# A change to a kernel

A Trainium2 kernel in raw Bass. Each change is traced through the code before it is run; then its result is given, and at the end why.

## The inputs

The reference program's inputs, by name, type and shape:

~~~text
x: float32 [1024, 512]
src: int32 [33792]
dst: int32 [33792]
edge_attr_128: float32 [33792, 128]
L0_gnn_weight: float32 [512, 512]
L0_gnn_bias: float32 [512]
L1_gnn_W1: float32 [512, 640]
L1_gnn_b1: float32 [512]
L1_gnn_W2: float32 [512, 512]
L1_gnn_b2: float32 [512]
L1_gnn_W_ih: float32 [1536, 512]
L1_gnn_W_hh: float32 [1536, 512]
L1_gnn_b_ih: float32 [1536]
L1_gnn_b_hh: float32 [1536]
L1_gnn_gamma: float32 [512]
L1_gnn_beta: float32 [512]
L1_gnn_run_mean: float32 [512]
L1_gnn_run_var: float32 [512]
L2_gnn_W: float32 [512, 1536]
L3_gnn_wc: float32 [512, 512]
L3_gnn_wn: float32 [512, 512]
L3_gnn_bias: float32 [512]
~~~

## The kernel

This version passes the check below. Parts that the changes do not touch are left out, as marked.

~~~python
from contextlib import ExitStack
import concourse.bass as bass
from concourse import mybir
ALU = mybir.AluOpType
ACT = mybir.ActivationFunctionType
F32 = mybir.dt.float32
F32R = mybir.dt.float32r
F16 = mybir.dt.float16
BF16 = mybir.dt.bfloat16
I32 = mybir.dt.int32
U16 = mybir.dt.uint16
AX_X = mybir.AxisListType.X
P = 128
KB = 256
EPS = 1e-5
FAR = 30000.0
BIG = 1.0e30
TINY = 1.0e-30
def gnn_kernel(nc, x, x_t, src_t, dst_t, attr_t, w0, b0, w1h_t, w1e_t, b1, w2_t, b2, wih_t, whh_t,
               bih, bhh, gamma, beta, run_mean, run_var, wqkv, wc, wn, b3, out):
    N, D = x.shape
    EA, E = attr_t.shape
    NB = N // P
    KD = D // P
    SUPER = 2
    TILES = E // P
    SUPERS = TILES // SUPER
    RING = 4
    NV = -(-(SUPERS + NB - 1) // RING) * RING
    TURNS = NV // RING
    NT = NV * SUPER
    CLEARED = 4 ** RING
    H = 8
    DH = D // H
    assert EA == P and TILES * P == E and TILES % SUPER == 0 and SUPER == 2 and N == 2 * 512 and D == 512
    p_dram = nc.dram_tensor("messages_dram", [N, D], F32, kind="Internal").ap()
    qk_dram = nc.dram_tensor("queries_keys_dram", [4, D, N], F32, kind="Internal").ap()
    with ExitStack() as ctx:
        def sb(name, shape, dt):
            return ctx.enter_context(nc.sbuf_tensor(name, shape, dt))
        def sem(name):
            return ctx.enter_context(nc.semaphore(name))
        base = -(-nc.sbuf_base // 64) * 64
        arena = sb("arena", [P, 190 * KB], F32)
        def fast(name, kb, shape):
            return nc.alloc_sbuf_tensor_at(name, shape, F32R, offset=base + int(kb * 1024))
        def at(kb, size_kb):
            return arena[:, int(kb * KB):int((kb + size_kb) * KB)]
        def rows(kb, n, width):
            return at(kb, n * width / KB).rearrange("p (a b) -> p a b", a=n)
        ct = rows(0, NB, N)
        xn = rows(32, NB, D)
        b0_s, b1_s = at(48, 2), at(50, 2)
        brz_s, bhh_rz = at(52, 4), at(56, 4)
        bin_s, bhn_s = at(60, 2), at(62, 2)
        bn_a, bn_b = at(64, 2), at(66, 2)
        mean_s, var_s = at(68, 2), at(70, 2)
        y_s = rows(72, 2, D)
        xt = rows(76, KD, N)
        sup = rows(92, NB, D)
        w0_s = rows(108, KD, D)
        adj_r = fast("adj_r", 116, [P, NB, N])
        sup_hi = fast("sup_hi", 164, [P, NB, D])
        sup_lo = fast("sup_lo", 92, [P, NB, D])
        oh_src = at(164, 16).bitcast(BF16).rearrange("p (v j n) -> p v j n", v=RING, j=SUPER)
        oh_dst = at(180, 2).bitcast(BF16).rearrange("p (k t n) -> p k t n", k=2, t=4)
        iota_i = at(186, 4).bitcast(I32)
        edge_i = at(126, 3)[:, 0:2 * TILES].bitcast(I32).rearrange("p (a t) -> p a t", a=2)
        ends_f, ends_v, plan_h = (at(kb, 2).bitcast(F16).rearrange("p (a t) -> p a t", a=2)[:, :, 0:NT]
                                  .rearrange("p a (v j) -> p a v j", j=SUPER) for kb in (129, 131, 133))
        tile_f, is_k = at(135, 1)[:, 0:NV], at(136, 1)[:, 0:NV]
        mask_h, plan_t = at(137, 1).bitcast(F16)[:, 0:NV], at(138, 2)[:, 0:NT].rearrange("p (v j) -> p v j", j=SUPER)
        step_f = at(184, 1)[:, 0:NV]
        deg_row = at(180, 4)[0:1, :]
        w1h_s, w1h_lo = rows(148, KD, D), fast("w1h_lo", 148, [P, KD, D])
        w1h_hi = [fast(f"w1h_hi_{k}", 108 + 2 * k, [P, D]) for k in range(KD)]
        h_hi, h_lo = ([fast(f"h_{n}_{u}", kb, [P, KD, P]) for u, kb in enumerate(kbs)] for n, kbs in
            (("hi", (180, 182)), ("lo", (184, 188))))
        p_s = rows(156, 4, D)
        w1e_s = at(186, 2)
        w2_s, w2_lo = rows(166, KD, D), fast("w2_lo", 166, [P, KD, D])
        w2_hi = [fast(f"w2_hi_{k}", kb, [P, D]) for k, kb in enumerate((72, 74, 48, 50))]
        b2_row = at(136, 2)[0:1, :]
        agg = rows(92, NB, D)
        attr_s = rows(108, RING, SUPER * P)
        gath = at(112, 16).rearrange("p (v j n) -> p v j n", v=RING, j=SUPER)
        msg = [at(kb, SUPER * D / KB) for kb in (128, 132, 174, 178)]
        msg_hi = fast("msg_hi", 136, [P, 2, SUPER * D])
        msg_lo = fast("msg_lo", 144, [P, 2, SUPER * D])
        oh_edge = fast("oh_edge", 152, [P, 2, 4, P])
        whh_s = rows(138, KD, 3 * D)
        parts = ((0, 2), (1, 2), (0, 0), (0, 1), (1, 0), (1, 1), (2, 0))
        EARLY = 4
        whh_hi = {kc: fast(f"whh_hi_{n}", kb, [P, D]) for n, (kc, kb) in enumerate(zip(parts, (56, 58, 68, 70, 48, 50, 136)))}
        whh_lo = {(k, c): fast(f"whh_lo_{k}_{c}", 138 + 6 * k + 2 * c, [P, D]) for k, c in parts}
        hx_hi, hx_lo = ([fast(f"hx_{n}_{u}", kb, [P, KD, P]) for u, kb in enumerate(kbs)] for n, kbs in
            (("hi", (162, 172)), ("lo", (186, 188))))
        wih_a = rows(174, 2, 3 * D)
        wih_b = rows(108, 2, 3 * D)
        agg_hi, agg_lo = fast("agg_hi", 120, [P, KD, N]), fast("agg_lo", 174, [P, KD, N])
        m_t = rows(92, KD, N)
        indeg_row = at(162, 4)[0:1, :]
        rz_s = rows(120, 2, 2 * D)
        n_s = rows(128, 2, D)
        d_s = rows(132, 2, D)
        x2_hi = fast("x2_hi", 76, [P, KD, N])
        x2_lo = fast("x2_lo", 104, [P, KD, N])
        stage = [fast(f"stage_{n}", kb, [P, 2, 512]) for n, kb in enumerate((64, 68, 120, 156))]
        q_h = [fast(f"q_h{n}", 92 + 12 * n, [P, N]) for n in range(2)]
        k_h = [fast(f"k_h{n}", 96 + 12 * n, [P, 2, N]) for n in range(2)]
        v_s = rows(124, NB, D)
        wq_s, wk_s, wv_s, wc_s, wn_s = (rows(kb, KD, D) for kb in (164, 140, 174, 156, 172))
        wq_lo, wk_lo, wv_lo, wc_lo, wn_lo = (fast(f"{n}_lo", kb, [P, KD, D]) for n, kb in
            (("wq", 164), ("wk", 140), ("wv", 174), ("wc", 156), ("wn", 172)))
        wq_hi, wk_hi, wv_hi, wc_hi, wn_hi = ([fast(f"{n}_hi_{k}", kb, [P, D]) for k, kb in enumerate(kbs)] for n, kbs in
            (("wq", (136, 162, 172, 186)), ("wk", (148, 150, 152, 154)), ("wv", (182, 184, 188, 160)),
             ("wc", (164, 166, 168, 170)), ("wn", (116, 118, 120, 122))))
        cnt_n = at(48, 16).bitcast(U16).rearrange("p (i n) -> p i n", i=NB)
        no_edge = at(140, 16).bitcast(BF16).rearrange("p (i n) -> p i n", i=NB)
        logit = rows(64, 2, N)
        prob = rows(164, 2, N)
# ... lines 122 to 126 left out
        ct_lo = [fast(f"ct_lo_{b}", 4 * b, [P, N]) for b in range(NB)]
        ident = sb("ident", [P, P], F32)
        ones = sb("ones", [P, P], F32)
        node_h = sb("node_h", [P, N], F16)
# ... lines 131 to 157 left out
        eps_s = sb("eps_s", [P, 1], F32)
        dinv = sb("dinv", [P, NB], F32)
        indeg = sb("indeg", [P, NB], F32)
        outdeg = sb("outdeg", [P, NB], F32)
        r_out = sb("r_out", [P, NB], F32)
        stats = sb("stats", [P, 4 * NB, 6], F32)
        mv = sb("mv", [P, 4 * NB, 2], F32)
        std = sb("std", [P, 4 * NB], F32)
        rstd = sb("rstd", [P, 4 * NB], F32)
        wide = sb("wide", [P, NB], F32)
        wide_n = sb("wide_n", [P, 1], F32)
        wide_i = sb("wide_i", [P, 1], I32)
        b3_s = sb("b3_s", [P, D], F32)
        low = sb("low", [P, H * NB], F32)
        den = sb("den", [P, H * NB], F32)
        rden = sb("rden", [P, H * NB], F32)
        ps = ctx.enter_context(nc.psum_tensor("ps", [P, 8, 512], F32))
        ps_flat = ps[:, :, :].rearrange("p a n -> p (a n)")
        phase = sem("phase")
        s_edges, s_x, s_xt, s_w0, s_bias, s_w1h, s_w1e, s_w2 = (sem(f"loaded_{n}") for n in
            ("edges", "x", "xt", "w0", "bias", "w1h", "w1e", "w2"))
        s_whh, s_wih, s_wq, s_wkv, s_wcn = (sem(f"loaded_{n}") for n in ("whh", "wih", "wq", "wkv", "wcn"))
        s_attr = [sem(f"attr_loaded_{u}") for u in range(RING)]
        s_gath = [sem(f"gathered_{u}") for u in range(RING)]
        s_pw = [sem(f"messages_stored_{u}") for u in range(4)]
        s_out = [sem(f"out_stored_{u}") for u in range(2)]
        const_set = sem("const_set")
        dve_step = sem("dve_step")
        act_step = sem("act_step")
        pool_step = sem("pool_step")
        idx_set = sem("idx_set")
        xb_set = sem("xb_set")
        below_set, below_sum, hits_set, hits_sum = (sem(n) for n in ("below_set", "below_sum", "hits_set", "hits_sum"))
        plan_set = sem("plan_set")
        rounds_done = sem("rounds_done")
        ends_set = sem("ends_set")
        gather_step, hot_step, dst_hot = sem("gather_step"), sem("hot_step"), sem("dst_hot")
        act_round = sem("act_round")
        sup_mm, sup_out = sem("sup_mm"), sem("sup_out")
# ... lines 197 to 202 left out
        attr_mm, pre_set, hi_set, lo_set, edge_hot, agg_mm, agg_free, agg_out = (sem(n) for n in
            ("attr_mm", "pre_set", "hi_set", "lo_set", "edge_hot", "agg_mm", "agg_free", "agg_out"))
        row_mm, row_out, mt_mm, mt_out, gate_mm, rz_pre, rz_set, n_pre, n_set, gate_free, bn_std = (sem(n) for n in
            ("row_mm", "row_out", "mt_mm", "mt_out", "gate_mm", "rz_pre", "rz_set", "n_pre", "n_set", "gate_free", "bn_std"))
        qkv_mm, qkv_out, cn_mm, cn_out, mask_out = (sem(n) for n in ("qkv_mm", "qkv_out", "cn_mm", "cn_out", "mask_out"))
        qk_hi, qk_lo = sem("qk_hi"), sem("qk_lo")
# ... lines 209 to 212 left out
        bn_set, whh_half, whh_split, whh_half_late, whh_split_late, hx_half, hx_split = (sem(n) for n in
            ("bn_set", "whh_half", "whh_split", "whh_half_late", "whh_split_late", "hx_half", "hx_split"))
# ... lines 215 to 223 left out
        def end_phase(eng, n):
            eng.drain().then_inc(phase, 1)
            eng.wait_ge(phase, 4 * n)
        def group(g):
            return g // (2 * KD), g % (2 * KD) // 2, g % 2
        def three_passes(pe, bank, k, a_hi, a_lo, b_hi, b_lo, start, stop):
            pe.matmul(bank, a_hi, b_hi, start=start, stop=False)
            pe.matmul(bank, a_hi, b_lo, start=False, stop=False)
            return pe.matmul(bank, a_lo, b_hi, start=False, stop=stop)
        def rounds(eng, body):
            eng.wait_ge(plan_set, 1)
            n = eng.value_load(rounds_i[0:1, 0:1], min_val=1, max_val=NB)
            with eng.Fori(0, NB) as r:
                with eng.If(r < n):
                    body(r)
        block = ctx.enter_context(nc.Block())
        @block.sync
        def _(sp):
            sp.dma_start(edge_i[:, 0, :], dst_t).then_inc(s_edges, 16)
            sp.dma_start(edge_i[:, 1, :], src_t).then_inc(s_edges, 16)
            sp.dma_start(w0_s, w0.rearrange("(k p) n -> p k n", p=P)).then_inc(s_w0, 16)
            sp.dma_start(xt, x_t.rearrange("(k p) n -> p k n", p=P)).then_inc(s_xt, 16)
            sp.dma_start(xn, x.rearrange("(b p) n -> p b n", p=P)).then_inc(s_x, 16)
            for dest, vec in ((b0_s, b0), (b1_s, b1), (brz_s, bih[0:2 * D]), (bhh_rz, bhh[0:2 * D]),
                              (bin_s, bih[2 * D:3 * D]), (bhn_s, bhh[2 * D:3 * D]), (bn_a, gamma),
                              (bn_b, beta), (mean_s, run_mean), (var_s, run_var), (b3_s[:], b3)):
                sp.dma_start(dest, vec.partition_broadcast(P)).then_inc(s_bias, 16)
            sp.dma_start(w1h_s, w1h_t.rearrange("(k p) n -> p k n", p=P)).then_inc(s_w1h, 16)
            sp.wait_ge(const_set, 7)
            sp.dma_start(w1e_s, w1e_t).then_inc(s_w1e, 16)
            for i in range(NB):
                sp.wait_ge(p_out, i + 1)
                sp.dma_start(p_dram[i * P:(i + 1) * P, :], p_s[:, i % 4, :]).then_inc(s_pw[i % 4], 16)
            sp.wait_ge(phase, 8)
            sp.dma_start(w2_s, w2_t.rearrange("(k p) n -> p k n", p=P)).then_inc(s_w2, 16)
            def edge_round(r):
                with sp.Fori(0, TURNS) as turn:
                    for u in range(RING):
                        v = turn * RING + u
                        first = sp.value_load(tile_i[0:1, bass.ds(v, 1)], min_val=0, max_val=SUPERS - 1)
                        sp.wait_ge(attr_mm, r * NV + v + 1)
                        sp.dma_start(attr_s[:, u, :], attr_t[:, bass.ds(first * (SUPER * P), SUPER * P)])\
                          .then_inc(s_attr[u], 16)
            rounds(sp, edge_round)
            sp.wait_ge(phase, 12)
            sp.dma_start(b2_row, b2.rearrange("(a n) -> a n", a=1)).then_inc(s_w1e, 16)
            sp.dma_start(whh_s, whh_t.rearrange("(k p) n -> p k n", p=P)).then_inc(s_whh, 16)
            sp.dma_start(wih_b, wih_t[2 * P:4 * P, :].rearrange("(k p) n -> p k n", p=P)).then_inc(s_wih_b, 16)
            sp.wait_ge(mt_mm, 2 * KD)
            sp.dma_start(wih_a, wih_t[0:2 * P, :].rearrange("(k p) n -> p k n", p=P)).then_inc(s_wih, 16)
            sp.dma_start(wq_s, wqkv[:, 0:D].rearrange("(k p) n -> p k n", p=P)).then_inc(s_wq, 16)
            sp.wait_ge(gate_mm, NB)
            sp.dma_start(wk_s, wqkv[:, D:2 * D].rearrange("(k p) n -> p k n", p=P)).then_inc(s_wkv, 16)
            sp.dma_start(wv_s, wqkv[:, 2 * D:3 * D].rearrange("(k p) n -> p k n", p=P)).then_inc(s_wkv, 16)
            for g in range(4 * KD):
                a, m, c = group(g)
                sp.wait_ge(qk_lo, g + 1)
                sp.dma_start(qk_dram[2 * a:2 * a + 2, m * P:(m + 1) * P, c * 512:(c + 1) * 512]
                             .rearrange("a p n -> p a n"), stage[g % 4][:, :, :].bitcast(F32)).then_inc(s_qk[g % 4], 16)
            for h in range(H):
                for g in range(2 * KD + h // 2 * 2, 2 * KD + h // 2 * 2 + 2):
                    sp.wait_ge(s_qk[g % 4], 16 * (g // 4 + 1))
                if h == 1:
# ... lines 287 to 304 left out
        def _(pool):
            pool.memset(ident[:], 0.0).then_inc(pool_step, 1)
            pool.iota(iota_i, pattern=[[1, N]], base=0, channel_multiplier=0).then_inc(pool_step, 1)
            pool.memset(ones[:], 1.0).then_inc(const_set, 1)
# ... lines 309 to 315 left out
            pool.tensor_copy(node_h[:], iota_i).then_inc(const_set, 1)
            pool.wait_ge(s_x, 16)
            pool.wait_ge(s_bias, 11 * 16)
            for i in range(NB):
                pool.tensor_tensor(xn[:, i, :], xn[:, i, :], b0_s, ALU.add).then_inc(xb_set, 1)
# ... lines 321 to 340 left out
            def split(whole, hi, lo, half_set, split_set):
                for k in range(KD):
                    pool.tensor_copy(hi[k][:], whole[:, k, :]).then_inc(half_set, 1)
                for k in range(KD):
                    pool.wait_ge(half_set, k + 1)
                    pool.tensor_tensor(lo[:, k, :], whole[:, k, :], hi[k][:].bitcast(F32), ALU.subtract)\
                        .then_inc(split_set, 1)
            end_phase(pool, 1)
            pool.wait_ge(s_w1h, 16)
            split(w1h_s, w1h_hi, w1h_lo, w1h_half, w1h_split)
            end_phase(pool, 2)
# ... lines 352 to 367 left out
                            ).then_inc(s_gath[u], 16)
            rounds(pool, gather_round)
            pool.wait_ge(s_w2, 16)
            split(w2_s, w2_hi, w2_lo, w2_half, w2_split)
            end_phase(pool, 3)
            pool.wait_ge(s_whh, 16)
            pool.wait_ge(bn_set, 1)
            for n, (k, c) in enumerate(parts[:EARLY]):
                pool.tensor_copy(whh_hi[k, c][:], whh_s[:, k, c * D:(c + 1) * D]).then_inc(whh_half, 1)
                pool.wait_ge(whh_half, n + 1)
                pool.tensor_tensor(whh_lo[k, c][:], whh_s[:, k, c * D:(c + 1) * D], whh_hi[k, c][:].bitcast(F32), ALU.subtract)\
                    .then_inc(whh_split, 1)
            pool.wait_ge(mt_mm, 2 * KD)
            for i in range(NB):
                if i >= 2:
                    pool.wait_ge(gate_mm, i - 1)
                s = slice(i * P, (i + 1) * P)
                pool.tensor_copy(hx_hi[i % 2][:], xt[:, :, s]).then_inc(hx_half, 1)
                pool.wait_ge(hx_half, i + 1)
                pool.tensor_tensor(hx_lo[i % 2][:], xt[:, :, s], hx_hi[i % 2][:].bitcast(F32), ALU.subtract).then_inc(hx_split, 1)
            pool.wait_ge(gate_mm, NB)
            pool.wait_ge(s_wq, 16)
            split(wq_s, wq_hi, wq_lo, wq_half, wq_split)
            end_phase(pool, 4)
            end_phase(pool, 5)
# ... lines 393 to 401 left out
        def _(act):
            def layer_std(n):
                act.wait_ge(var_set, n + 1)
                act.activation(std[:, n:n + 1], mv[:, n, 1:2], ACT.Sqrt, bias=eps_s[:, 0:1]).then_inc(std_set, 1)
            def turned(n, dest, bank):
                act.wait_ge(t_mm, n + 1)
                i = n % NB
                act.activation(dest[:, :, i * P:(i + 1) * P],
                               ps[:, bank, :].rearrange("p (k n) -> p k n", k=KD), ACT.Copy).then_inc(t_out, 1)
            for i in range(NB):
                act.wait_ge(sup_mm, i + 1)
                act.activation(sup[:, i, :], ps[:, i % 4, :], ACT.Copy).then_inc(sup_out, 1)
            def place(b):
                return ps[:, 2 * (b % 4):2 * (b % 4) + 2, :].rearrange("p a n -> p (a n)")
            act.wait_ge(seed_mm, 1)
            for b in range(4):
                act.activation(place(b), zero_s[:, 0:1].broadcast_to([P, N]), ACT.Copy).then_inc(count_free, 1)
            act.wait_ge(plan_set, 1)
            for b in range(NB):
                end = act.value_load(end_i[0:1, b:b + 1], min_val=0, max_val=NB * NV)
                act.wait_ge(count_mm, end + RING)
                act.activation(ct[:, b, :], place(b), ACT.Copy, accum_out=indeg[:, b:b + 1]).then_inc(ct_set, 1)
                act.activation(adj_r[:, b, :], place(b), ACT.Sign).then_inc(adj_set, 1)
                if b < 4:
                    act.wait_ge(ct_set, b + 1)
                    act.wait_ge(adj_set, b + 1)
                    act.activation(place(b), zero_s[:, 0:1].broadcast_to([P, N]), ACT.Copy).then_inc(count_free, 1)
            end_phase(act, 1)
            for c in range(2):
                act.wait_ge(row_mm, c + 1)
                act.activation(deg_row[0:1, c * 512:(c + 1) * 512], ps[0:1, 4 + c, :], ACT.Sqrt).then_inc(row_out, 1)
            act.wait_ge(dinv_set, 1)
            for b in range(NB):
                act.activation(sup_hi[:, b, :], sup[:, b, :], ACT.Copy, scale=dinv[:, b:b + 1]).then_inc(sup_scaled, 1)
            for i in range(NB + 2):
                if i < NB:
                    layer_std(i)
                if i >= 2:
                    n = i - 2
                    turned(n, xt, 4 + n % 2)
                    if n >= 2:
                        act.wait_ge(p_mm, n - 1)
                    act.activation(h_hi[n % 2][:], ps[:, 4 + n % 2, :].rearrange("p (k n) -> p k n", k=KD), ACT.Copy)\
                       .then_inc(h_half, 1)
            end_phase(act, 2)
            act.wait_ge(seed_mm, 2)
            for b in range(4):
                act.activation(ps[:, 4 + b, :], zero_s[:, 0:1].broadcast_to([P, D]), ACT.Copy).then_inc(agg_free, 1)
            def relu_round(r):
                def flush(v, b):
                    act.wait_ge(agg_mm, r * NV + v + (1 + RING))
                    act.sem_inc(act_round, 1)
                    bank = ps[:, bass.ds(b % 4 + 4, 1), :].rearrange("p a n -> p (a n)")
                    act.activation(arena[:, bass.ds(b * D + 92 * KB, D)], bank, ACT.Copy).then_inc(agg_out, 1)
                    act.wait_ge(agg_out, b + 1)
                    act.sem_inc(act_round, 1)
                    act.activation(bank, zero_s[:, 0:1].broadcast_to([P, D]), ACT.Copy).then_inc(agg_free, 1)
                with act.Fori(0, TURNS) as turn:
                    for u in range(RING):
# ... lines 461 to 464 left out
                        ended = act.value_load(last_i[0:1, bass.ds(v, 1)], min_val=0, max_val=NB)
                        with act.If(ended > 0):
                            flush(v - 2, ended - 1)
                final = act.value_load(blk_i[0:1, NV - 1:NV], min_val=0, max_val=NB - 1)
                flush(NV - 1, final + r)
            rounds(act, relu_round)
            end_phase(act, 3)
            for b in range(NB):
                turned(NB + b, agg_hi, b % 2)
            act.activation(var_s, var_s, ACT.Sqrt, bias=eps_s[:, 0:1]).then_inc(bn_std, 1)
            for c in range(2):
                act.wait_ge(row_mm, c + 3)
                act.activation(indeg_row[0:1, c * 512:(c + 1) * 512], ps[0:1, 2 + c, :], ACT.Copy).then_inc(row_out, 1)
            for g in range(2 * KD):
                act.wait_ge(mt_mm, g + 1)
                act.activation(m_t[:, g % KD, (g // KD) * 512:(g // KD + 1) * 512], ps[:, 4 + g % 4, :], ACT.Copy)\
                   .then_inc(mt_out, 1)
            act.wait_ge(s_whh, 16)
            for k, c in parts[EARLY:]:
                act.activation(whh_hi[k, c][:], whh_s[:, k, c * D:(c + 1) * D], ACT.Copy).then_inc(whh_half_late, 1)
            for i in range(NB + 1):
                if i < NB:
                    act.wait_ge(rz_pre, i + 1)
                    act.activation(rz_s[:, i % 2, :], rz_s[:, i % 2, :], ACT.Sigmoid).then_inc(rz_set, 1)
                    act.wait_ge(n_pre, i + 1)
                    act.activation(n_s[:, i % 2, :], n_s[:, i % 2, :], ACT.Tanh).then_inc(n_set, 1)
                if i == NB:
                    for n in range(4):
                        turned(2 * NB + n, x2_hi, n)
# ... lines 494 to 499 left out
            for whole, hi in ((wk_s, wk_hi), (wv_s, wv_hi)):
                for k in range(KD):
                    act.activation(hi[k][:], whole[:, k, :], ACT.Copy).then_inc(wk_half, 1)
            for g in range(4 * KD + NB):
                act.wait_ge(qkv_mm, g + 1)
                bank = ps[:, 6 + g % 2, :]
                if g < 4 * KD:
                    if g >= 4:
                        act.wait_ge(s_qk[g % 4], 16 * (g // 4))
                    act.activation(stage[g % 4][:, 0, :], bank, ACT.Copy,
                                   scale=-float(DH) ** -0.5 if g < 2 * KD else 1.0).then_inc(qk_hi, 1)
                else:
                    act.activation(v_s[:, g - 4 * KD, :], bank, ACT.Copy).then_inc(qkv_out, 1)
                if g < NB:
                    act.wait_ge(cn_mm, g + 1)
                    act.activation(cnt_n[:, g, :], ps[:, 2 + 2 * (g % 2):4 + 2 * (g % 2), :].rearrange("p a n -> p (a n)"),
                                   ACT.Copy, accum_out=outdeg[:, g:g + 1]).then_inc(cn_out, 1)
            end_phase(act, 5)
            def exps(u):
                act.wait_ge(s_low, u + 1)
                act.activation(logit[:, u % 2, :], logit[:, u % 2, :], ACT.Exp, bias=low[:, u:u + 1], scale=-1.0)\
                   .then_inc(s_exp, 1)
            def prob_out(u):
                for c in range(2):
                    act.wait_ge(s_tr, 2 * u + c + 1)
                    if u >= 2:
                        act.wait_ge(s_pv, u - 1)
                    act.activation(prob_t[:, u % 2, c * 512:(c + 1) * 512], ps[:, 4 + c, :], ACT.Copy)\
                       .then_inc(s_tout, 1)
            U = H * NB
# ... lines 530 to 535 left out
            for i in range(NB + 3):
# ... lines 537 to 540 left out
                if i >= 3:
                    act.wait_ge(bet_mm, i - 2)
                    act.activation(bet_hi[:, i - 3, :], ps[:, 2 + (i - 3) % 2, :], ACT.Copy).then_inc(bet_out, 1)
            for b in range(NB):
                act.activation(ct_hi[b][:], ct[:, b, :], ACT.Copy).then_inc(ct_half, 1)
            for i in range(NB):
                layer_std(3 * NB + i)
        @block.tensor
        def _(pe):
            def turn_block(n, source, bank, free=None):
                for k in range(KD):
                    mm = pe.transpose(ps[:, bank, k * P:(k + 1) * P], source[:, n % NB, k * P:(k + 1) * P], ident[:])
                mm.then_inc(t_mm, 1)
            pe.wait_ge(const_set, 7)
            pe.wait_ge(below_set, NB - 1)
            pe.matmul(ps[:, 6, 0:NB - 1], ones[:], below[:, 0:NB - 1], start=True, stop=True).then_inc(below_sum, 1)
            pe.wait_ge(s_w0, 16)
            pe.wait_ge(s_xt, 16)
            for i in range(NB):
                if i >= 4:
                    pe.wait_ge(sup_out, i - 3)
                if i == 3:
                    pe.wait_ge(hits_set, 1)
                    pe.matmul(ps[:, 7, 0:1], ones[:], hits[:], start=True, stop=True).then_inc(hits_sum, 1)
                for k in range(KD):
                    mm = pe.matmul(ps[:, i % 4, :], xt[:, k, i * P:(i + 1) * P], w0_s[:, k, :],
                                   start=(k == 0), stop=(k == KD - 1))
                mm.then_inc(sup_mm, 1)
            pe.sem_inc(count_mm, RING)
            pe.wait_ge(sup_out, NB)
            pe.wait_ge(hits_sum, 2)
            for bank in range(8):
                mm = pe.matmul(ps[:, bank, :], node_h[:, 0:P], node_h[:, 0:512], start=True, stop=True)
            mm.then_inc(seed_mm, 1)
            def count_round(r):
                ahead = pe.snap(r * CLEARED + r % 4 * sum(4 ** u for u in range(RING)))
                with pe.Fori(0, TURNS) as turn:
# ... lines 578 to 581 left out
                    for u in range(RING):
# ... lines 583 to 586 left out
                        for j in range(SUPER):
                            for c in range(2):
                                mm = pe.matmul(ps_flat[:, bass.ds(place + c * 512, 512)],
                                               oh_dst[:, u // 2, u % 2 * SUPER + j, :],
                                               oh_src[:, u, j, c * 512:(c + 1) * 512],
                                               start=False, stop=False, skip_group_check=True)
                        mm.then_inc(count_mm, 1)
            rounds(pe, count_round)
# ... lines 595 to 601 left out
            for i in range(NB):
                if i % 4 == 0:
                    pe.wait_ge(row_out, i // 4 + 1)
                pe.transpose(ps[:, 7, i:i + 1], deg_row[0:1, i * P:(i + 1) * P], ident[0:1, 0:1])
            pe.wait_ge(wide_set, 1)
            pe.matmul(ps[:, 7, NB:NB + 1], ones[:], wide_n[:], start=True, stop=True).then_inc(deg_mm, 1)
            pe.wait_ge(s_w1h, 16)
            for i in range(NB + 4):
                if i < NB:
# ... lines 611 to 637 left out
            pe.sem_inc(agg_mm, RING)
            pe.wait_ge(s_w1e, 16)
            for bank in range(4, 8):
                mm = pe.matmul(ps[:, bank, :], node_h[:, 0:P], node_h[:, 0:512], start=True, stop=True)
            mm.then_inc(seed_mm, 1)
            def edge_round(r):
                def attr_products(turn, u):
                    g = r * NV + turn * RING + u
                    slot = u % RING
                    pe.wait_ge(s_attr[slot], (r * TURNS + turn + u // RING) * 16 + 16)
                    pe.wait_ge(pre_set, g + (RING - 1))
                    for j in range(SUPER):
                        mm = pe.matmul(ps[:, 2 * (u % 2) + j, :], attr_s[:, slot, j * P:(j + 1) * P], w1e_s,
                                       start=True, stop=True)
                    mm.then_inc(attr_mm, 1)
                def body(turn, last):
                    for u in range(RING):
# ... lines 655 to 662 left out
                        for j in range(SUPER):
                            for part in (msg_hi, msg_lo):
                                mm = pe.matmul(ps[:, bass.ds(b % 4 + 4, 1), :].rearrange("p a n -> p (a n)"),
                                               oh_edge[:, u // 2, u % 2 * SUPER + j, :], part[:, u % 2, j * D:(j + 1) * D],
                                               start=False, stop=False, skip_group_check=True)
                        mm.then_inc(agg_mm, 1)
                for u in range(3):
                    attr_products(0, u)
                with pe.Fori(0, TURNS - 1) as turn:
                    body(turn, False)
                body(TURNS - 1, True)
            rounds(pe, edge_round)
            end_phase(pe, 3)
            for b in range(NB):
                if b >= 2:
                    pe.wait_ge(agg_out_t, b - 1)
                turn_block(NB + b, agg, b % 2)
            for b in range(NB):
                mm = pe.transpose(ps[0:1, 2 + b // 4, (b % 4) * P:(b % 4 + 1) * P], indeg[:, b:b + 1], ident[:])
                if b % 4 == 3:
                    mm.then_inc(row_mm, 1)
            pe.wait_ge(w2_split, KD)
            pe.wait_ge(s_w1e, 32)
            for g in range(2 * KD):
                c, m = g // KD, g % KD
                pe.wait_ge(agg_out_t, 4 * c + 4)
                if g >= 4:
                    pe.wait_ge(mt_out, g - 3)
                f, n = slice(m * P, (m + 1) * P), slice(c * 512, (c + 1) * 512)
                for k in range(KD):
                    three_passes(pe, ps[:, 4 + g % 4, :], k, w2_hi[k][:, f], w2_lo[:, k, f], agg_hi[:, k, n], agg_lo[:, k, n],
                                 start=(k == 0), stop=False)
                pe.wait_ge(row_out, c + 3)
                pe.matmul(ps[:, 4 + g % 4, :], b2_row[0:1, m * P:(m + 1) * P], indeg_row[0:1, c * 512:(c + 1) * 512],
                          start=False, stop=True).then_inc(mt_mm, 1)
            pe.wait_ge(s_whh, 16)
            pe.wait_ge(s_wih_b, 16)
            pe.wait_ge(mt_out, 2 * KD)
            for i in range(NB):
                if i >= 2:
                    pe.wait_ge(gate_free, i - 1)
                q = 4 * (i % 2)
                s = slice(i * P, (i + 1) * P)
                for n, (k, c) in enumerate([(k, 2) for k in (3, 2, 0, 1)] + [(k, c) for k in (3, 0, 1, 2) for c in range(2)]):
                    bank, start, stop = ps[:, q + c + (c == 2), :], k == 3, k == 1 and c == 2
                    if n == 2:
                        pe.wait_ge(hx_split, i + 1)
# ... lines 710 to 712 left out
                    if (k, c) in parts:
                        three_passes(pe, bank, k, hx_hi[i % 2][:, k, :], hx_lo[i % 2][:, k, :], whh_hi[k, c][:], whh_lo[k, c][:],
                                     start=start, stop=stop)
                    else:
                        pe.matmul(bank, xt[:, k, s], whh_s[:, k, c * D:(c + 1) * D], start=start, stop=stop)
                for k in (2, 3, 0, 1):
                    if i == 0 and k == 0:
                        pe.wait_ge(s_wih, 16)
                    wih = wih_a if k < 2 else wih_b
                    for c in range(3):
                        mm = pe.matmul(ps[:, q + c, :], m_t[:, k, s], wih[:, k % 2, c * D:(c + 1) * D],
                                       start=(k == 2 and c == 2), stop=(k == 1))
                mm.then_inc(gate_mm, 1)
# ... lines 726 to 768 left out
            def scores(u):
                h, i = u // NB, u % NB
                if u >= 2:
                    pe.wait_ge(s_low, u - 1)
                if i == 0:
                    pe.wait_ge(s_head[h % 2], 64 * (h // 2 + 1))
                for c in range(2):
                    for a in range(2):
                        mm = pe.matmul(ps[:, 2 * (u % 2) + c, :], q_h[h % 2][:, i * P:(i + 1) * P],
                                       k_h[h % 2][:, a, c * 512:(c + 1) * 512], start=(a == 0), stop=(a == 1))
                mm.then_inc(s_mm, 1)
            def turn_probs(u):
                pe.wait_ge(s_prob, u + 1)
                for b in range(NB):
                    if b % 4 == 0 and u >= 1:
                        pe.wait_ge(s_tout, 2 * u - 1 + b // 4)
                    mm = pe.transpose(ps[:, 4 + b // 4, (b % 4) * P:(b % 4 + 1) * P],
                                      prob[:, u % 2, b * P:(b + 1) * P], ident[:])
                    if b % 4 == 3:
                        mm.then_inc(s_tr, 1)
            def weigh(u):
                h, i = u // NB, u % NB
                if i == 0 and h >= 2:
                    pe.wait_ge(s_att, h - 1)
                for b in range(NB):
                    if b % 4 == 0:
                        pe.wait_ge(s_tout, 2 * u + 1 + b // 4)
                    mm = pe.matmul(ps[:, 6 + h % 2, i * DH:(i + 1) * DH], prob_t[:, u % 2, b * P:(b + 1) * P],
                                   v_s[:, b, h * DH:(h + 1) * DH], start=(b == 0), stop=(b == NB - 1))
                mm.then_inc(s_pv, 1)
            U = H * NB
# ... lines 800 to 847 left out
        def _(dve):
            done = [0]
            def link(ins):
                done[0] += 1
                ins.then_inc(dve_step, 1)
                dve.wait_ge(dve_step, done[0])
            def norm_stats(n):
                link(dve.bn_stats(stats[:, n, :], y_s[:, n % 2, :]))
                dve.bn_aggr(mv[:, n, :], stats[:, n, :]).then_inc(var_set, 1)
            def norm_apply(n):
                dve.wait_ge(std_set, n + 1)
                link(dve.reciprocal(rstd[:, n:n + 1], std[:, n:n + 1]))
                dve.tensor_scalar(xn[:, n % NB, :], y_s[:, n % 2, :], mv[:, n, 0:1], rstd[:, n:n + 1],
                                  ALU.subtract, ALU.mult).then_inc(x_set, 1)
            flat = lambda t: t[:, :, :].rearrange("p v j -> p (v j)")
            dve.memset(flat(ends_f[:, 0])[:, TILES:NT], FAR)
            dve.memset(flat(ends_f[:, 1])[:, TILES:NT], 0.0)
            dve.wait_ge(s_edges, 32)
            for a in range(2):
                ins = dve.tensor_copy(flat(ends_f[:, a])[:, 0:TILES], edge_i[:, a, :])
# ... lines 868 to 918 left out
            def edge_tables():
                link(dve.memset(step_f[:, 0:2], 0.0))
                link(dve.tensor_tensor(step_f[:, 2:NV], blk[:, 1:NV - 1], blk[:, 0:NV - 2], ALU.subtract))
                link(dve.scalar_tensor_tensor(step_f[:, 2:NV], blk[:, 0:NV - 2], 1.0, step_f[:, 2:NV], ALU.add, ALU.mult))
                link(dve.tensor_copy(last_i[:], step_f))
                link(dve.tensor_copy(blk_i[:], blk[:]))
                link(dve.tensor_tensor(step_f, visit_f[:], blk[:], ALU.subtract))
                link(dve.tensor_scalar(step_f, step_f, float(SUPERS - 1), None, ALU.min))
                link(dve.tensor_copy(tile_i[:], step_f))
                link(dve.tensor_copy(src_i[:], src_v))
# ... lines 929 to 937 left out
            def start_tables():
                link(dve.scalar_tensor_tensor(rel[:], blk_b, -float(P), dst_v, ALU.mult, ALU.add))
            def next_tables(tables_set, steps):
                dve.tensor_scalar(rel[:], rel[:], open_p[:, 0:1], None, ALU.add).then_inc(tables_set, 1)
                dve.wait_ge(tables_set, steps + 2)
                dve.sem_inc(rounds_done, 1)
# ... lines 944 to 967 left out
            for b in range(NB):
                diag = adj_r[:, b, b * P:(b + 1) * P]
                dve.tensor_tensor(diag, diag.bitcast(F32), ident[:], ALU.add).then_inc(adj_set, 1)
            dve.tensor_scalar(wide[:], indeg[:], 4096.0, 0.0, ALU.is_gt, ALU.add, accum_out=wide_n[:]).then_inc(wide_set, 1)
            edge_tables()
            dve.wait_ge(deg_mm, 1)
# ... lines 974 to 981 left out
            def messages(n):
                dve.wait_ge(p_mm, n + 1)
                if n >= 4:
                    dve.wait_ge(s_pw[n % 4], 16)
                dve.tensor_tensor(p_s[:, n % 4, :], ps[:, 6 + n % 2, :], b1_s, ALU.add).then_inc(p_out, 1)
# ... lines 987 to 1008 left out
            def edge_round(r):
                def one_hots(turn, k):
                    v = turn * RING + 2 * k
                    dve.wait_ge(agg_mm, r * NV + v + 2)
                    where = rel[:, bass.ds(v, 2), :]
                    dve.tensor_tensor(oh_edge[:, k, :, :], node_f[:].unsqueeze(1).broadcast_to([P, 4, P]),
                                      where.rearrange("p v j -> p (v j)").unsqueeze(2).broadcast_to([P, 4, P]),
                                      ALU.is_equal).then_inc(edge_hot, 1)
                def add(turn, u):
                    dve.wait_ge(attr_mm, r * NV + turn * RING + u + (1 + RING))
                    dve.wait_ge(s_gath[u % RING], (r * TURNS + turn + u // RING) * 32 + 32)
                    dve.tensor_tensor(msg[u % RING], ps[:, 2 * (u % 2):2 * (u % 2) + 2, :].rearrange("p a n -> p (a n)"),
                                      gath[:, u % RING, :, :].rearrange("p j n -> p (j n)"), ALU.add).then_inc(pre_set, 1)
                def low_part(turn, u):
                    dve.wait_ge(hi_set, r * NV + turn * RING + u + 1)
                    dve.scalar_tensor_tensor(msg_lo[:, u % 2, :], msg[u], 0.0, msg_hi[:, u % 2, :].bitcast(F32),
                                             ALU.max, ALU.subtract).then_inc(lo_set, 1)
                def body(turn, last):
                    for u in range(RING):
                        if u % 2 == 0:
                            one_hots(turn, u // 2)
                        low_part(turn, u)
                        if u + 2 < RING or not last:
                            add(turn, u + 2)
                add(0, 0)
                add(0, 1)
                with dve.Fori(0, TURNS - 1) as turn:
                    body(turn, False)
                body(TURNS - 1, True)
                dve.wait_ge(edge_hot, r * (TURNS * 2) + TURNS * 2)
                next_tables(edge_tables_set, r)
            rounds(dve, edge_round)
            end_phase(dve, 3)
            def turned_low(n, x_hi, x_lo, bank, x_out):
                dve.wait_ge(t_out, n + 1)
                i = n % NB
                c = slice(i * P, (i + 1) * P)
                dve.tensor_tensor(x_lo[:, :, c], ps[:, bank, :].rearrange("p (k n) -> p k n", k=KD),
                                  x_hi[:, :, c].bitcast(F32), ALU.subtract).then_inc(x_out, 1)
            for b in range(NB):
                turned_low(NB + b, agg_hi, agg_lo, b % 2, agg_out_t)
            dve.wait_ge(bn_std, 1)
            link(dve.reciprocal(var_s, var_s))
            link(dve.tensor_tensor(bn_a, bn_a, var_s, ALU.mult))
            link(dve.tensor_tensor(mean_s, mean_s, bn_a, ALU.mult))
            link(dve.tensor_tensor(bn_b, bn_b, mean_s, ALU.subtract))
            dve.sem_inc(bn_set, 1)
            for n, (k, c) in enumerate(parts[EARLY:]):
                dve.wait_ge(whh_half_late, n + 1)
                dve.tensor_tensor(whh_lo[k, c][:], whh_s[:, k, c * D:(c + 1) * D], whh_hi[k, c][:].bitcast(F32), ALU.subtract)\
                   .then_inc(whh_split_late, 1)
            for i in range(NB + 1):
                if i < NB:
                    q = 4 * (i % 2)
# ... lines 1063 to 1099 left out
            def lowest(u):
                dve.wait_ge(s_mm, u + 1)
                if u >= 2:
                    dve.wait_ge(s_prob, u - 1)
                dve.tensor_tensor_reduce(out=logit[:, u % 2, :],
                                         in0=ps[:, 2 * (u % 2):2 * (u % 2) + 2, :].rearrange("p a n -> p (a n)"),
                                         in1=no_edge[:, u % NB, :], scale=1.0, scalar=3.0e38, op0=ALU.add,
                                         op1=ALU.min, accum_out=low[:, u:u + 1]).then_inc(s_low, 1)
            def probs(u):
                dve.wait_ge(s_exp, u + 1)
                if u >= 2:
                    dve.wait_ge(s_tr, 2 * u - 2)
                dve.scalar_tensor_tensor(prob[:, u % 2, :], logit[:, u % 2, :], 1.0, cnt_n[:, u % NB, :], ALU.mult,
                                         ALU.mult, accum_out=den[:, u:u + 1]).then_inc(s_prob, 1)
            def head_out(h):
                dve.wait_ge(s_pv, NB * (h + 1))
                c = slice(h * NB, (h + 1) * NB)
                link(dve.tensor_scalar(rden[:, c], den[:, c], TINY, None, ALU.max))
                link(dve.reciprocal(rden[:, c], rden[:, c]))
                dve.tensor_tensor(att[:, :, h * DH:(h + 1) * DH], ps[:, 6 + h % 2, :].rearrange("p (i f) -> p i f", i=NB),
                                  rden[:, c].unsqueeze(2).broadcast_to([P, NB, DH]), ALU.mult).then_inc(s_att, 1)
            U = H * NB
            for u in range(U + 1):
# ... lines 1123 to 1164 left out
def build(nc, aps, out):
    gnn_kernel(nc, *aps, out)
def kernel(**inputs):
# ... lines 1168 to 1171 left out
    def a(name):
        return _np.asarray(inputs[name])
    def c(v):
        return _np.ascontiguousarray(v)
# ... lines 1176 to 1178 left out
    laid = {
        "x": c(x),
        "x_t": c(x.T),
        "src_t": c(a("src").reshape(tiles, 128).T),
        "dst_t": c(a("dst").reshape(tiles, 128).T),
        "attr_t": c(a("edge_attr_128").T),
        "w0": c(a("L0_gnn_weight")),
        "b0": c(a("L0_gnn_bias")),
        "w1h_t": c(w1[:, :hd].T),
        "w1e_t": c(w1[:, hd:].T),
        "b1": c(a("L1_gnn_b1")),
        "w2_t": c(a("L1_gnn_W2").T),
        "b2": c(a("L1_gnn_b2")),
        "wih_t": c(a("L1_gnn_W_ih").T),
        "whh_t": c(a("L1_gnn_W_hh").T),
        "bih": c(a("L1_gnn_b_ih")),
        "bhh": c(a("L1_gnn_b_hh")),
        "gamma": c(a("L1_gnn_gamma")),
        "beta": c(a("L1_gnn_beta")),
        "run_mean": c(a("L1_gnn_run_mean")),
        "run_var": c(a("L1_gnn_run_var")),
        "wqkv": c(a("L2_gnn_W")),
        "wc": c(a("L3_gnn_wc")),
        "wn": c(a("L3_gnn_wn")),
        "b3": c(a("L3_gnn_bias")),
    }
    nc = _bacc.Bacc("TRN2", target_bir_lowering=False, num_devices=1)
    arrays, aps = {}, []
    for name, value in laid.items():
        arrays[f"in_{name}_dram"] = value
        aps.append(nc.dram_tensor(f"in_{name}_dram", value.shape, _mybir.dt.from_np(value.dtype),
                                  kind="ExternalInput").ap())
    out = nc.dram_tensor("out_0_dram", x.shape, _mybir.dt.float32, kind="ExternalOutput").ap()
# ... lines 1212 to 1215 left out
~~~

## The check

Each version is built for the chip and then run in the instruction-level simulator with its race detector on. The run must end, and the outputs must be finite and agree with the reference within bounds. A version can fail by a data race, a semaphore race, a deadlock, NaN or inf, wrong values, a read of memory that it has not written, or a refusal by the build. The simulator fills memory that was never written with NaN and refuses most reads of bytes that still belong to an earlier tile.

## Change 1, to the kernel above

~~~diff
--- before.py
+++ after.py
@@ -80,7 +80,7 @@
         w1e_s = at(186, 2)
         w2_s, w2_lo = rows(166, KD, D), fast("w2_lo", 166, [P, KD, D])
         w2_hi = [fast(f"w2_hi_{k}", kb, [P, D]) for k, kb in enumerate((72, 74, 48, 50))]
-        b2_row = at(136, 2)[0:1, :]
+        b2_s = at(136, 2)[:, 0:KD]
         agg = rows(92, NB, D)
         attr_s = rows(108, RING, SUPER * P)
         gath = at(112, 16).rearrange("p (v j n) -> p v j n", v=RING, j=SUPER)
@@ -99,7 +99,7 @@
         wih_b = rows(108, 2, 3 * D)
         agg_hi, agg_lo = fast("agg_hi", 120, [P, KD, N]), fast("agg_lo", 174, [P, KD, N])
         m_t = rows(92, KD, N)
-        indeg_row = at(162, 4)[0:1, :]
+        indeg_all = at(162, 4)
         rz_s = rows(120, 2, 2 * D)
         n_s = rows(128, 2, D)
         d_s = rows(132, 2, D)
@@ -174,13 +174,14 @@
         ps = ctx.enter_context(nc.psum_tensor("ps", [P, 8, 512], F32))
         ps_flat = ps[:, :, :].rearrange("p a n -> p (a n)")
         phase = sem("phase")
-        s_edges, s_x, s_xt, s_w0, s_bias, s_w1h, s_w1e, s_w2 = (sem(f"loaded_{n}") for n in
-            ("edges", "x", "xt", "w0", "bias", "w1h", "w1e", "w2"))
+        s_edges, s_x, s_w0, s_bias, s_w1h, s_w1e, s_w2 = (sem(f"loaded_{n}") for n in
+            ("edges", "x", "w0", "bias", "w1h", "w1e", "w2"))
         s_whh, s_wih, s_wq, s_wkv, s_wcn = (sem(f"loaded_{n}") for n in ("whh", "wih", "wq", "wkv", "wcn"))
         s_attr = [sem(f"attr_loaded_{u}") for u in range(RING)]
         s_gath = [sem(f"gathered_{u}") for u in range(RING)]
         s_pw = [sem(f"messages_stored_{u}") for u in range(4)]
         s_out = [sem(f"out_stored_{u}") for u in range(2)]
+        s_xt = [sem(f"loaded_xt_{c}") for c in range(2)]
         const_set = sem("const_set")
         dve_step = sem("dve_step")
         act_step = sem("act_step")
@@ -242,7 +243,9 @@
             sp.dma_start(edge_i[:, 0, :], dst_t).then_inc(s_edges, 16)
             sp.dma_start(edge_i[:, 1, :], src_t).then_inc(s_edges, 16)
             sp.dma_start(w0_s, w0.rearrange("(k p) n -> p k n", p=P)).then_inc(s_w0, 16)
-            sp.dma_start(xt, x_t.rearrange("(k p) n -> p k n", p=P)).then_inc(s_xt, 16)
+            for c in range(2):
+                sp.dma_start(xt[:, :, c * 512:(c + 1) * 512], x_t[:, c * 512:(c + 1) * 512].rearrange("(k p) n -> p k n", p=P))\
+                  .then_inc(s_xt[c], 16)
             sp.dma_start(xn, x.rearrange("(b p) n -> p b n", p=P)).then_inc(s_x, 16)
             for dest, vec in ((b0_s, b0), (b1_s, b1), (brz_s, bih[0:2 * D]), (bhh_rz, bhh[0:2 * D]),
                               (bin_s, bih[2 * D:3 * D]), (bhn_s, bhh[2 * D:3 * D]), (bn_a, gamma),
@@ -266,7 +269,7 @@
                           .then_inc(s_attr[u], 16)
             rounds(sp, edge_round)
             sp.wait_ge(phase, 12)
-            sp.dma_start(b2_row, b2.rearrange("(a n) -> a n", a=1)).then_inc(s_w1e, 16)
+            sp.dma_start(b2_s, b2).then_inc(s_w1e, 16)
             sp.dma_start(whh_s, whh_t.rearrange("(k p) n -> p k n", p=P)).then_inc(s_whh, 16)
             sp.dma_start(wih_b, wih_t[2 * P:4 * P, :].rearrange("(k p) n -> p k n", p=P)).then_inc(s_wih_b, 16)
             sp.wait_ge(mt_mm, 2 * KD)
@@ -474,11 +477,8 @@
             act.activation(var_s, var_s, ACT.Sqrt, bias=eps_s[:, 0:1]).then_inc(bn_std, 1)
             for c in range(2):
                 act.wait_ge(row_mm, c + 3)
-                act.activation(indeg_row[0:1, c * 512:(c + 1) * 512], ps[0:1, 2 + c, :], ACT.Copy).then_inc(row_out, 1)
-            for g in range(2 * KD):
-                act.wait_ge(mt_mm, g + 1)
-                act.activation(m_t[:, g % KD, (g // KD) * 512:(g // KD + 1) * 512], ps[:, 4 + g % 4, :], ACT.Copy)\
-                   .then_inc(mt_out, 1)
+                act.activation(indeg_all[:, c * 512:(c + 1) * 512], ps[:, 2 + c, :], ACT.Copy).then_inc(row_out, 1)
+            act.wait_ge(mt_mm, 2 * KD)
             act.wait_ge(s_whh, 16)
             for k, c in parts[EARLY:]:
                 act.activation(whh_hi[k, c][:], whh_s[:, k, c * D:(c + 1) * D], ACT.Copy).then_inc(whh_half_late, 1)
@@ -555,8 +555,9 @@
             pe.wait_ge(below_set, NB - 1)
             pe.matmul(ps[:, 6, 0:NB - 1], ones[:], below[:, 0:NB - 1], start=True, stop=True).then_inc(below_sum, 1)
             pe.wait_ge(s_w0, 16)
-            pe.wait_ge(s_xt, 16)
             for i in range(NB):
+                if i % 4 == 0:
+                    pe.wait_ge(s_xt[i // 4], 16)
                 if i >= 4:
                     pe.wait_ge(sup_out, i - 3)
                 if i == 3:
@@ -678,11 +679,11 @@
                     pe.wait_ge(agg_out_t, b - 1)
                 turn_block(NB + b, agg, b % 2)
             for b in range(NB):
-                mm = pe.transpose(ps[0:1, 2 + b // 4, (b % 4) * P:(b % 4 + 1) * P], indeg[:, b:b + 1], ident[:])
+                mm = pe.matmul(ps[:, 2 + b // 4, (b % 4) * P:(b % 4 + 1) * P], indeg[:, b:b + 1].broadcast_to([P, P]), ident[:],
+                               start=True, stop=True)
                 if b % 4 == 3:
                     mm.then_inc(row_mm, 1)
             pe.wait_ge(w2_split, KD)
-            pe.wait_ge(s_w1e, 32)
             for g in range(2 * KD):
                 c, m = g // KD, g % KD
                 pe.wait_ge(agg_out_t, 4 * c + 4)
@@ -690,11 +691,9 @@
                     pe.wait_ge(mt_out, g - 3)
                 f, n = slice(m * P, (m + 1) * P), slice(c * 512, (c + 1) * 512)
                 for k in range(KD):
-                    three_passes(pe, ps[:, 4 + g % 4, :], k, w2_hi[k][:, f], w2_lo[:, k, f], agg_hi[:, k, n], agg_lo[:, k, n],
-                                 start=(k == 0), stop=False)
-                pe.wait_ge(row_out, c + 3)
-                pe.matmul(ps[:, 4 + g % 4, :], b2_row[0:1, m * P:(m + 1) * P], indeg_row[0:1, c * 512:(c + 1) * 512],
-                          start=False, stop=True).then_inc(mt_mm, 1)
+                    mm = three_passes(pe, ps[:, 4 + g % 4, :], k, w2_hi[k][:, f], w2_lo[:, k, f], agg_hi[:, k, n],
+                                      agg_lo[:, k, n], start=(k == 0), stop=(k == KD - 1))
+                mm.then_inc(mt_mm, 1)
             pe.wait_ge(s_whh, 16)
             pe.wait_ge(s_wih_b, 16)
             pe.wait_ge(mt_out, 2 * KD)
@@ -1047,6 +1046,13 @@
                                   x_hi[:, :, c].bitcast(F32), ALU.subtract).then_inc(x_out, 1)
             for b in range(NB):
                 turned_low(NB + b, agg_hi, agg_lo, b % 2, agg_out_t)
+            dve.wait_ge(s_w1e, 32)
+            for g in range(2 * KD):
+                c, m = g // KD, g % KD
+                dve.wait_ge(row_out, c + 3)
+                dve.wait_ge(mt_mm, g + 1)
+                dve.scalar_tensor_tensor(m_t[:, m, c * 512:(c + 1) * 512], indeg_all[:, c * 512:(c + 1) * 512], b2_s[:, m:m + 1],
+                                         ps[:, 4 + g % 4, :], ALU.mult, ALU.add).then_inc(mt_out, 1)
             dve.wait_ge(bn_std, 1)
             link(dve.reciprocal(var_s, var_s))
             link(dve.tensor_tensor(bn_a, bn_a, var_s, ALU.mult))
@@ -1188,7 +1194,7 @@
         "w1e_t": c(w1[:, hd:].T),
         "b1": c(a("L1_gnn_b1")),
         "w2_t": c(a("L1_gnn_W2").T),
-        "b2": c(a("L1_gnn_b2")),
+        "b2": c(a("L1_gnn_b2").reshape(-1, 128).T),
         "wih_t": c(a("L1_gnn_W_ih").T),
         "whh_t": c(a("L1_gnn_W_hh").T),
         "bih": c(a("L1_gnn_b_ih")),
~~~

### Trace

1. The hunks in order:
 - `b2_row` (1 partition, 2 KB at 136) becomes `b2_s = at(136, 2)[:, 0:KD]`, i.e. [128, 4].
 - `indeg_row` becomes `indeg_all = at(162, 4)` on 128 partitions.
 - `s_xt` becomes a list of two semaphores.
 - The load of `xt` becomes two DMAs of 512 columns.
 - The `b2` DMA goes to `b2_s`.
 - ScalarE writes `indeg_all` from banks 2 and 3, and its `m_t` loop is replaced by `act.wait_ge(mt_mm, 2 * KD)`.
 - TensorE waits `s_xt[i // 4]` at i = 0 and 4.
 - The in-degree transposes become broadcast matmuls into banks 2 and 3. The waits on `s_w1e` and `row_out` and the bias matmul leave TensorE.
 - VectorE gains eight `scalar_tensor_tensor` writes of `m_t`, incrementing `mt_out`.
 - The host lays `b2` out as [128, 4].

2. Split load of `xt`: block i reads columns i*128 to i*128+127. Blocks 0 to 3 lie in columns 0 to 511, covered by `s_xt[0]` >= 16; block 4 is the first in 512 to 1023 and waits `s_xt[1]`. Each semaphore has one DMA and reaches 16 once. The printed lines show no other use of `s_xt`. This closes.

3. Layout of `b2`: `reshape(-1, 128).T` gives element [p, m] = b2[m*128 + p]. Output row p of group m in `m_t[:, m, ...]` is feature m*128 + p, because the stationary slice is `f = slice(m * P, (m + 1) * P)`. So `b2_s[:, m:m + 1]` is the right per-partition scalar. DMA shapes are [128, 4] on both sides.

4. Broadcast matmul: the stationary operand is `indeg[:, b:b + 1].broadcast_to([P, P])`, moving operand `ident`. out[q, n] = sum over k of indeg[k, b] * ident[k, n] = indeg[n, b] on every q. For b = 0..3 it fills bank 2, for 4..7 bank 3. Does `start=True` four times in a bank spoil earlier columns? The Trainium skill's page on PSUM says a `first_mm` matmul clears the bits, not the data, and nothing accumulates here. `row_mm` steps at b = 3 and 7. ScalarE reads bank 2 + c after `row_mm` >= c + 3, as before. The values are right.

5. The VectorE operation: `in0` is `indeg_all` in SBUF, the scalar a [128, 1] SBUF pointer, `in1` one PSUM bank of 512 fp32, output SBUF. One tensor input comes from PSUM, so the operands are legal. Result: indeg * b2 + bank, which equals the old bias matmul. `row_out` is c + 3 after phase-2's two increments, which matches.

6. Could the moved loop deadlock? TensorE group g >= 4 waits `mt_out` >= g - 3. VectorE's group g waits `mt_mm` >= g + 1, `row_out` and `s_w1e` >= 32. ScalarE makes `row_out` from `row_mm`, which TensorE issues before the groups. At g = 4 VectorE has only needed `mt_mm` 1. GpSimd waits `bn_set`, which VectorE posts after the loop; nothing in the loop waits on GpSimd except `w2_split`, issued earlier. No cycle.

7. Bank reuse: the gates wait `mt_out` >= 8 before writing banks 0 to 7, so VectorE has evacuated banks 4 to 7. ScalarE's reads of banks 2 and 3 precede `row_out` 4, which VectorE waited on. Closed.

8. Does the removal move any reader beyond a point that others treated as "done"? Formerly `b2_row` and `indeg_row` were read by TensorE before each `mt_mm` increment, so `mt_mm` = 8 meant both were dead. Now VectorE reads both after `mt_mm`, so every wait on `mt_mm` >= 8 has to be tested against these bytes. `mt_mm` = 8 does imply `mt_out` >= 4, since TensorE's g = 7 waits `mt_out` >= 4. Groups 4 to 7 on VectorE may still be outstanding.

9. GpSimd after `pool.wait_ge(mt_mm, 2 * KD)`: `hx_hi[0]` at 162, 4*128*4 = 2048 bytes, covers 162 to 164. That is `indeg_all` columns 0 to 511, read by groups 0 to 3 only. `mt_out` >= 4 covers those, so this place closes. `hx_hi[1]` is at 172 and `hx_lo` at 186 and 188, away from `indeg_all`.

10. SP after `sp.wait_ge(mt_mm, 2 * KD)`: it issues `wih_a` (174 to 186) and then `wq_s = rows(164, KD, D)`, 8 KB from 164 to 172. `indeg_all` columns 512 to 1023 are 164 to 166. VectorE groups 4 to 7 read those columns with `indeg_all[:, c * 512:(c + 1) * 512]`, c = 1. Does SP wait on `mt_out`? No line between the wait and the DMA does. For g = 7, VectorE and SP are released by the same increment of `mt_mm` to 8, so DMA write and VectorE read have no order. The DMA's latency only makes the bad order unlikely.

11. ScalarE after `act.wait_ge(mt_mm, 2 * KD)` and `act.wait_ge(s_whh, 16)`: it writes `whh_hi` for `parts[4:]`, at 48, 50 and 136. The last, `whh_hi[2, 0]`, is 2 KB from 136 to 138 on all partitions. `b2_s` is the first 16 bytes of the same 136. VectorE reads `b2_s[:, m:m + 1]` for g = 4..7 until its last instruction. The old loop waited for each `mt_mm` and TensorE was the reader, so it was ordered. Now does anything hold ScalarE for `mt_out`? Its own `mt_out` increments went with the removed loop, and the new wait is on `mt_mm`. The two earlier activations take time but order nothing. So g = 7 reads `b2_s` while ScalarE may overwrite it with a rounded weight: a second unordered pair.

12. Other readers: `w2_hi` at 48 and 50 and `w2_lo` are still read by TensorE only, finished at `mt_mm` 8. `m_t` at 92 to 108 replaces `agg`, whose transposes completed before `agg_out_t`. VectorE's late `whh_lo` follows its own loop. These close.

13. Forecast: values and progress hold up, but two reuses of SBUF keyed on `mt_mm` >= 8 no longer cover VectorE's reads, at 136 (`whh_hi[2, 0]` against `b2_s`) and at 164 (`wq_s` DMA against `indeg_all`). Both exist on every schedule as unordered accesses, and the race detector should report one as a data race. The left-out lines do not lie between the quoted waits and these writes.

Verdict before the run: it fails with a data race (chance of passing: 5 in 100).

### Result

The version failed with a data race.

~~~text
RaceCondition: Single-core race (core 0)
WRITE(whh_hi_6_75) without proper synchronization with prior op READ(arena) which is DVE instruction #959, but this WRITE is only synchronized with DVE instructions through #958.
Prior Instruction I-6796 : DVE TensorScalarPtr wait:S[mt_mm]>=5 out=[dt.float32@arena_set+24064:[[48640, 128], [1, 512]]] in=[dt.float32@arena_set+41984:[[48640, 128], [1, 512]], dt.float32@arena_set+34816:[[48640, 128], [1, 1]], dt.float32@ps_set+2048:[[4096, 128], [1, 512]]] op0=AluOpType.mult reverse0=False op1=AluOpType.add reverse1=False apply_transpose=False is_tensor_scalar_addr=False is_scalar_tensor_tensor=True is_tensor_tensor_scan=False negate_second_output=False  update:S[mt_out]++1
Current Instruction I-1365 : ACT Activation out=[dt.float32r@whh_hi_6_75_set:[[512, 128], [1, 512]]] in=[dt.float32@arena_set+38400:[[48640, 128], [1, 512]], 0, 1, 0] func=ActivationFunctionType.Copy  update:S[whh_half_late]++1
~~~

## Trying a fix

Step 11 found it: READ(arena) is VectorE's g = 4, `mt_mm` >= 5, reading `b2_s` at 34816 = 136 * 256; `whh_hi_6` overwrites it after #958, g = 3. Step 10's `wq_s` is the twin. Both writers need `mt_out` = 8, which VectorE's last read posts.

~~~diff
--- before.py
+++ after.py
@@ -275,4 +275,5 @@
             sp.wait_ge(mt_mm, 2 * KD)
             sp.dma_start(wih_a, wih_t[0:2 * P, :].rearrange("(k p) n -> p k n", p=P)).then_inc(s_wih, 16)
+            sp.wait_ge(mt_out, 2 * KD)
             sp.dma_start(wq_s, wqkv[:, 0:D].rearrange("(k p) n -> p k n", p=P)).then_inc(s_wq, 16)
             sp.wait_ge(gate_mm, NB)
@@ -479,5 +480,5 @@
                 act.wait_ge(row_mm, c + 3)
                 act.activation(indeg_all[:, c * 512:(c + 1) * 512], ps[:, 2 + c, :], ACT.Copy).then_inc(row_out, 1)
-            act.wait_ge(mt_mm, 2 * KD)
+            act.wait_ge(mt_out, 2 * KD)
             act.wait_ge(s_whh, 16)
             for k, c in parts[EARLY:]:
~~~

VectorE's eighth `mt_out` increment follows all reads of `b2_s` and `indeg_all`, and it waited for `mt_mm` 8, so TensorE's reads of `w2_hi` and `w2_lo` stay ordered too. From SP and ScalarE, which now wait on `mt_out`, the loop needs only transfers issued earlier on SP and `row_out` made earlier on ScalarE, so no cycle arises. The count of eight is reached once. A remaining risk is a reuse in left-out lines or wrong values that the race hid; both look unlikely. Chance of passing: 90 in 100.

The patched version passed the check.

The run confirms the two waits together, not on a chip; neither hunk was tested alone, so the one before `wq_s` rests on the code. The patch cures the fault and keeps all of the change. It orders slightly more than needed: the `whh_hi` writes at 48 and 50 need only `mt_mm` 8, but now also wait for VectorE's last groups. The printed lines show no further place to mend.

## Why change 1 failed

The rule that decides the case is that a wait before a reuse must cover the last reader; it comes from the code and the message. In the passing kernel the same write to 136 was safe: TensorE itself read `b2_row` and `indeg_row` before each `mt_mm` increment. The change moved the reader past that increment without moving the waits. A chip could be harmed (not run): the Trainium skill's overview calls unsynchronised access to one memory a real hazard, and a late VectorE group would take a weight as bias.

The trace in hindsight. The forecast was right. Steps 8 and 11 decided it: step 8 derived that `mt_mm` = 8 guarantees only `mt_out` >= 4, and step 11 found the write that relied on it. Step 11 argued with g = 7, while the report names g = 4, inside its stated 4 to 7. Step 10's second fault, `wq_s` at 164 against `indeg_all` columns 512 to 1023, is not named by the message and no run showed it; the patched version removes it by the wait before `wq_s`. Step 9 holds, and GpSimd is covered a second time: before its wait for `mt_mm` it has waited for `bn_set`, which VectorE posts after its whole `m_t` loop.

To carry over. When a change moves the last read of a reused buffer to another engine, recheck every later writer whose wait counted on the old reader's semaphore, and work out how many of the new reads that count really proves.
